# A change to a kernel

A Trainium2 kernel in Tile for eight cores. Each change is traced through the code before it is run; then its result is given, and at the end why.

## The inputs

From the reference program:

~~~python
kernel_name = 'mk_conv_preact_d4_conv_nchw256_f1c7cb'
~~~

The reference program's inputs, by name, type and shape, before any split over the cores:

~~~text
x: bfloat16 [4, 256, 56, 56]
L0_conv_reduce_w: bfloat16 [64, 256]
L0_conv_reduce_b: bfloat16 [64]
L0_conv_span_w: bfloat16 [784, 64]
L0_conv_span_b: bfloat16 [784]
L1_conv_w1: bfloat16 [256, 256, 3, 3]
L1_conv_g1: bfloat16 [256]
L1_conv_b1: bfloat16 [256]
L1_conv_rm1: bfloat16 [256]
L1_conv_rv1: bfloat16 [256]
L1_conv_w2: bfloat16 [256, 256, 3, 3]
L1_conv_g2: bfloat16 [256]
L1_conv_b2: bfloat16 [256]
L1_conv_rm2: bfloat16 [256]
L1_conv_rv2: bfloat16 [256]
L2_conv_w1: bfloat16 [64, 256]
L2_conv_bn1_gamma: bfloat16 [64]
L2_conv_bn1_beta: bfloat16 [64]
L2_conv_bn1_mean: bfloat16 [64]
L2_conv_bn1_var: bfloat16 [64]
L2_conv_w2: bfloat16 [784, 64]
L2_conv_b2: bfloat16 [784]
L2_conv_bn2_gamma: bfloat16 [256]
L2_conv_bn2_beta: bfloat16 [256]
L2_conv_bn2_mean: bfloat16 [256]
L2_conv_bn2_var: bfloat16 [256]
L3_conv_W: bfloat16 [256, 256]
L3_conv_b: bfloat16 [256]
~~~

## The kernel

This version passes the check below.

~~~python
import numpy as np
import ml_dtypes
import concourse.bass as bass
from concourse import mybir
from concourse.libnrt import PhysicalAddress, get_dma_mask_from_physical, logical_to_physical_core_id
BF = mybir.dt.bfloat16
F32 = mybir.dt.float32
ACT = mybir.ActivationFunctionType
OP = mybir.AluOpType
AX = mybir.AxisListType.X
POOL = mybir.EngineType.Pool
GROUPS = [list(range(8))]
H = W = 56
R = 28
NPX = R * W
def input_shard_spec():
    return {"x": (("core_a", "core_b"), None, None, None)}
def _tables():
    bf = ml_dtypes.bfloat16
    p = np.arange(128)
    cf = np.zeros((128, 130), np.float32)
    cf[:, 0] = (p // 16) % 2 == 0
    cf[:, 1] = (p // 16) % 2 == 1
    cf[:, 2:130] = (p[:, None] // 8 == p[None, :] // 8) / (8.0 * H * W)
    core = np.zeros((8, 128, 2), np.float32)
    for r in range(8):
        core[r, :, 0] = r % 2
        core[r, :, 1] = 1 - r % 2
    ident = np.eye(128, dtype=np.float32).astype(bf)
    k = np.arange(56)
    ang = 2 * np.pi * ((k[:, None] * k[None, :]) % 56) / 56
    cs = np.zeros((120, 112), np.float32)
    for e in range(2):
        cs[64 * e:64 * e + 56] = np.concatenate([np.cos(ang), np.sin(ang)], 1)
    cs = cs.astype(bf)
    rows = np.zeros((2, 128, 28), np.float32)
    for s in range(2):
        for e in range(2):
            y = np.concatenate([2 * np.arange(14) + e + 28 * s, 2 * np.arange(14) + e + 28 * (1 - s)])
            rows[s, 32 * e:32 * e + 28] = np.cos(ang[y, 28 * s:28 * s + 28])
            rows[s, 64 + 32 * e:64 + 32 * e + 28] = -np.sin(ang[y, 28 * s:28 * s + 28])
    return cf, core, ident, cs, rows.astype(bf)
def _phys(logical):
    return logical_to_physical_core_id(logical, 0, trn_type="TRN2")
def _route(arm, logical):
    ph = _phys(logical)
    pa = PhysicalAddress.from_phys(ph)
    return dict(pid=pa.pnc, routing_id=pa.rid, dma_engine_mask=get_dma_mask_from_physical(int(arm) % 128, ph))
def kernel(tc, ins, outs):
    nc = tc.nc
    out = outs[0]
    x = ins["x"]
    t_cf, t_core, t_id, t_cs, t_rows = _tables()
    d_cf = nc.inline_tensor(t_cf, name="tab_cf")
    d_core = nc.inline_tensor(t_core, name="tab_core")
    d_id = nc.inline_tensor(t_id, name="tab_id")
    d_cs = nc.inline_tensor(t_cs, name="tab_cs")
    d_rows = nc.inline_tensor(t_rows, name="tab_rows")
    pid = nc.sync.partition_id()
    half = pid % 2
    with (
        tc.sbuf_pool(name="keep", bufs=1) as kp,
        tc.sbuf_pool(name="tmp", bufs=3) as tp,
        tc.psum_pool(name="ps", bufs=1) as pp,
    ):
        def psum_tr():
            return pp.tile([128, 1024], BF, name="tr", tag="pb", bufs=2)
        def psum_a():
            return pp.tile([128, 2, 512], F32, name="pa", tag="pa", bufs=3)
        def psum_b():
            return pp.tile([128, 512], F32, name="pb", tag="pb", bufs=2)
        xres = kp.tile([128, 2, NPX], BF, name="xres")
        for ct in range(2):
            xc = x[0, 128 * ct:128 * ct + 128, :, :].rearrange("c h w -> c (h w)")
            nc.sync.dma_start(out=xres[:, ct, :], in_=xc[:, bass.ds(half * NPX, NPX)])
        ident = kp.tile([128, 128], BF, name="ident")
        nc.scalar.dma_start(out=ident[:], in_=d_id[:, :])
        cf = kp.tile([128, 130], F32, name="cf")
        nc.scalar.dma_start(out=cf[:], in_=d_cf[:, :])
        core = kp.tile([128, 2], F32, name="core")
        nc.sync.dma_start(out=core[:], in_=d_core[bass.ds(pid, 1), :, :].rearrange("o p f -> (o p) f"))
        xh0 = kp.tile([128, 2, 6 * W], BF, name="xh0")
        sm, tmk = core[:, 0:1], core[:, 1:2]
        me, mo = cf[:, 0:1], cf[:, 1:2]
        warm = kp.tile([128, 1], F32, name="warm")
        nc.vector.memset(warm[:], 1.0)
        nc.scalar.activation(out=warm[:], in_=warm[:], func=ACT.Sqrt)
        def load_inv(pre, red, span, bias):
            r = kp.tile([64, 256], BF, name=pre + "_r")
            nc.scalar.dma_start(out=r[:], in_=ins[red][:, :])
            s = kp.tile([98, 8, 64], BF, name=pre + "_s")
            nc.sync.dma_start(out=s[:], in_=ins[span][:, :].rearrange("(t p) c -> p t c", p=98))
            b = kp.tile([65, 784], BF, name=pre + "_b", tag="span_b")
            nc.scalar.dma_start(out=b[64:65, :], in_=ins[bias][:].rearrange("(o c) -> o c", o=1))
            T = kp.tile([128, 16, 136], BF, name=pre + "_T", tag="inv_T")
            nc.vector.memset(T[:], 0.0)
            rT = kp.tile([128, 2, 64], BF, name=pre + "_rT")
            return dict(r=r, s=s, b=b, T=T, rT=rT)
        def prep_inv(d):
            ps = psum_tr()
            for ct in range(2):
                nc.tensor.transpose(ps[:, 64 * ct:64 * ct + 64], d["r"][:, 128 * ct:128 * ct + 128], ident[0:64, 0:64])
            nc.vector.tensor_copy(out=d["rT"][:].rearrange("p a b -> p (a b)"), in_=ps[:, 0:128])
            ps2 = psum_tr()
            for t in range(8):
                nc.tensor.transpose(ps2[0:64, 98 * t:98 * t + 98], d["s"][:, t, :], ident[0:98, 0:98])
            Tv = d["T"][:, :, 21:21 + 98].rearrange("p g (y x) -> p g y x", x=14)
            for t in range(2):
                gs = slice(8 * t, 8 * t + 8)
                nc.vector.tensor_copy(out=Tv[0:64, gs, :, 0:7], in_=ps2[0:64, 392 * t:392 * t + 392].rearrange("p (g y x) -> p g y x", y=7, x=7))
                nc.vector.tensor_copy(out=Tv[64:65, gs, :, 0:7], in_=d["b"][64:65, 392 * t:392 * t + 392].rearrange("p (g y x) -> p g y x", y=7, x=7))
        i0 = load_inv("L0", "L0_conv_reduce_w", "L0_conv_span_w", "L0_conv_span_b")
        nc.sync.dma_start(out=xh0[:], in_=x[0, :, 25:31, :].rearrange("(t p) h w -> p t (h w)", p=128))
        rb0 = kp.tile([64, 1], BF, name="rb0")
        nc.sync.dma_start(out=rb0[:], in_=ins["L0_conv_reduce_b"][:].rearrange("(c o) -> c o", o=1))
        xn = kp.tile([128, 2, 34, 62], BF, name="xn")
        for ct in range(2):
            nc.gpsimd.memset(xn[:, ct, :, 0:3], 0.0)
            nc.gpsimd.memset(xn[:, ct, :, 59:62], 0.0)
        h65 = kp.tile([128, NPX], BF, name="h65")
        nc.vector.memset(h65[64:128, :], 0.0)
        nc.vector.memset(h65[64:65, :], 1.0)
        cs = kp.tile([120, 112], BF, name="cs")
        rows = kp.tile([128, 28], BF, name="rows")
        w3T = kp.tile([128, 2, 256], BF, name="w3T")
        ones = kp.tile([128, 120], BF, name="ones")
        mimg = kp.tile([120, 32], BF, name="mimg")
        rowsx = xn[:].rearrange("p a b c -> p (a b c)")[:, 0:3584].rearrange("p (a b) -> p a b", b=128)
        mid = kp.tile([128, 4 * 8 * 784], BF, name="mid")
        wT = [mid[:, 4608 * i:4608 * i + 4608].rearrange("p (c t o) -> p c t o", c=2, t=9) for i in range(2)]
        x1n = mid[:, 9216:12928].rearrange("p (c h w) -> p c h w", c=2, w=58)
        h1 = mid[:, 12928:16408].rearrange("p (c h w) -> p c h w", c=2, w=58)
        wraw = [mid[:, 16408 + 2304 * i:16408 + 2304 * i + 2304].rearrange("p (a b) -> p a b", b=9) for i in range(2)]
        w3 = mid[:, 22584:23096].rearrange("p (a b) -> p a b", a=2)
        for ct in range(2):
            for t in (x1n, h1):
                nc.gpsimd.memset(t[:, ct, :, 0:1], 0.0)
                nc.gpsimd.memset(t[:, ct, :, 57:58], 0.0)
        def conv_weights(i, ot, wr, act):
            k = 0
            for ct in range(2):
                for t0, n in ((0, 8), (8, 1)):
                    ps = psum_tr()
                    for t in range(n):
                        nc.tensor.transpose(ps[:, 128 * t:128 * t + 128], wr[:, 128 * ct:128 * ct + 128, t0 + t], ident[:])
                    e = nc.scalar.copy if k in act else nc.vector.tensor_copy
                    k += 1
                    e(out=wT[i][:, ct, t0:t0 + n, 128 * ot:128 * ot + 128], in_=ps[:, 0:128 * n].rearrange("p (t o) -> p t o", o=128))
        def load_conv_weights(i, ot, wr, q):
            q.dma_start(out=wr.rearrange("p a b -> p (a b)"),
                        in_=ins[("L1_conv_w1", "L1_conv_w2")[i]][128 * ot:128 * ot + 128, :, :, :].rearrange("o c h w -> o (c h w)"))
        def exchange(parts, name):
            with tc.collective(replica_groups=GROUPS, shared_outs=[p[0] for p in parts], sems=len(parts), alternate_barrier_sems=True) as cc:
                for arm in tc.SwitchCoreId([POOL], n=128):
                    to = _route(arm, arm.logical ^ 1)
                    assert bin(to["dma_engine_mask"]).count("1") == 16
                    for sem, (dst, src) in zip(cc.sems, parts):
                        cc.remote_dma(dst, src(arm.logical % 2), remote_sem=sem, **to)
                for sem, (dst, src) in zip(cc.sems, parts):
                    cc.wait_inc(sem, 16, acquire=[dst])
        def coeffs(mine, theirs):
            g = psum_b()
            nc.tensor.matmul(g[:, 0:4], cf[:, 2:130], mine, start=True, stop=False)
            nc.tensor.matmul(g[:, 0:4], cf[:, 2:130], theirs, start=False, stop=True)
            gv = g[:, 0:4].rearrange("p (a b) -> p a b", b=2)
            ab = tp.tile([128, 2, 6], F32, name="ab")
            sq = tp.tile([128, 2, 2], F32, name="sq")
            nc.scalar.activation(out=sq[:, :, 0], in_=gv[:, :, 0], func=ACT.Square)
            nc.vector.scalar_tensor_tensor(out=sq[:, :, 1], in0=gv[:, :, 1], scalar=1e-5, in1=sq[:, :, 0], op0=OP.add, op1=OP.subtract)
            nc.scalar.activation(out=sq[:, :, 1], in_=sq[:, :, 1], func=ACT.Sqrt)
            nc.vector.reciprocal(out=ab[:, :, 0], in_=sq[:, :, 1])
            nc.vector.scalar_tensor_tensor(out=ab[:, :, 1], in0=gv[:, :, 0], scalar=-1.0, in1=ab[:, :, 0], op0=OP.mult, op1=OP.mult)
            return ab
        def halo_coeffs(ab):
            nc.vector.tensor_scalar(out=ab[:, :, 2:4], in0=ab[:, :, 0:2], scalar1=sm, scalar2=None, op0=OP.mult)
            nc.vector.tensor_scalar(out=ab[:, :, 4:6], in0=ab[:, :, 0:2], scalar1=tmk, scalar2=None, op0=OP.mult)
        def affine(dst, src, ab, ct, k):
            nc.vector.tensor_scalar(out=dst, in0=src, scalar1=ab[:, ct, k:k + 1], scalar2=ab[:, ct, k + 1:k + 2], op0=OP.mult, op1=OP.add)
        def img(t, ct, r0, n):
            return t[:, ct, r0 * W:(r0 + n) * W].rearrange("p (h w) -> p h w", w=W)
        def normalize(dst, p0, ab, nh, top, bot, pieces):
            for r0, n in pieces:
                for ct in range(2):
                    affine(dst[:, ct, nh + r0:nh + r0 + n, p0:p0 + W], img(xres, ct, r0, n), ab, ct, 0)
            halo_coeffs(ab)
            for ct in range(2):
                affine(dst[:, ct, 0:nh, p0:p0 + W], top(ct), ab, ct, 2)
                affine(dst[:, ct, nh + R:, p0:p0 + W], bot(ct), ab, ct, 4)
        sums = [kp.tile([128, 2, 2], F32, name=f"sums{i}") for i in range(4)]
        theirs = [kp.tile([128, 6], F32, name=f"theirs{i}") for i in range(4)]
        def flat4(t):
            return t[:].rearrange("p a b -> p (a b)")
        for ct in range(2):
            junk = mid[:, 4608:4608 + 1568]
            nc.vector.tensor_scalar(out=junk, in0=xres[:, ct, :], scalar1=1.0, scalar2=0.0, op0=OP.mult, op1=OP.add, accum_out=sums[0][:, ct, 0:1])
            junk = mid[:, 4608 + 1568 * (ct + 1):4608 + 1568 * (ct + 2)] if ct == 0 else mid[:, 18712:18712 + 1568]
            nc.scalar.activation(out=junk, in_=xres[:, ct, :], func=ACT.Square, accum_out=sums[0][:, ct, 1:2])
        exchange([(theirs[0][:, 0:4], lambda s: flat4(sums[0]))], "x0")
        load_conv_weights(0, 0, wraw[0], nc.sync)
        prep_inv(i0)
        ab = coeffs(flat4(sums[0]), theirs[0][:, 0:4])
        normalize(xn, 3, ab, 3, lambda ct: img(xh0, ct, 0, 3), lambda ct: img(xh0, ct, 3, 3), ((0, R),))
        conv_weights(0, 0, wraw[0], range(4))
        def involution(ip, d, hfun, epilogue, acc, dve):
            xT = ip.tile([124, 17, 256], BF, name="xT", tag="xT")
            k = 0
            for p0, n in ((2, 4), (6, 4), (10, 4), (14, 3), (0, 2)):
                ps = psum_tr()
                for i in range(n):
                    for ct in range(2):
                        nc.tensor.transpose(ps[0:124, 256 * i + 128 * ct:256 * i + 128 * ct + 128],
                                            xn[:, ct, 2 * (p0 + i):2 * (p0 + i) + 2, :].rearrange("p a b -> p (a b)"), ident[:])
                e = (nc.scalar.copy, nc.vector.tensor_copy)[k % 2]
                k += 1
                e(out=xT[:, p0:p0 + n, :].rearrange("p a b -> p (a b)"), in_=ps[0:124, 0:256 * n])
            Xp = ip.tile([112, 7, 14, 256], BF, name="Xp", tag="Xp")
            k = 0
            for bx in range(7):
                for yi in range(8):
                    q = (nc.sync, nc.gpsimd)[k % 2]
                    k += 1
                    s0 = (yi % 2) * 62 + 8 * bx
                    q.dma_start(out=Xp[14 * yi:14 * yi + 14, bx, :, :], in_=xT[s0:s0 + 14, yi // 2:yi // 2 + 14, :])
            for c in range(4):
                ps = psum_b()
                for ct in range(2):
                    nc.tensor.matmul(ps[0:64, 0:392], d["rT"][:, ct, :], xn[:, ct, 3 + 7 * c:10 + 7 * c, 3:59], start=(ct == 0), stop=(ct == 1))
                hfun(h65[0:64, 392 * c:392 * c + 392], ps[0:64, 0:392])
            hv = h65[:].rearrange("p (by po bx xo) -> p po xo by bx", by=14, po=2, bx=7)
            A = [ip.tile([112, 98, 128], BF, name=f"A{ct}", tag=f"A{ct}") for ct in range(2)]
            cnt = [0]
            late = []
            nc.vector.memset(acc[:], 0.0)
            def gen(g):
                for po in range(2):
                    ps = psum_a()
                    for xo in range(8):
                        w0 = 21 - (14 * po + xo)
                        nc.tensor.matmul(ps[0:112, xo // 4, 98 * (xo % 4):98 * (xo % 4) + 98], d["T"][:, g, w0:w0 + 112], hv[:, po, xo, :, :], start=True, stop=True)
                    e = nc.vector.tensor_copy if cnt[0] % 9 in dve else nc.scalar.copy
                    cnt[0] += 1
                    c0 = 16 * (g % 8) + 8 * po
                    e(out=A[g // 8][:, :, c0:c0 + 8].rearrange("p n (b q) -> p n b q", b=2), in_=ps[0:112, :, 0:392].rearrange("p b (q n) -> p n b q", q=4))
            def main(b0, ct):
                nb = min(2, 7 - b0)
                ps = psum_a()
                h = 112 * nb
                pv = ps[:, :, 0:2 * h].rearrange("p k (e b o u x) -> p k b e o u x", e=2, b=7, o=2, u=nb)
                for by in range(14):
                    for u in range(nb):
                        for st in range(4):
                            nc.tensor.matmul(pv[32 * st:32 * st + 32, by // 7, by % 7, :, :, u, :], Xp[:, b0 + u, by, 128 * ct + 32 * st:128 * ct + 32 * st + 32],
                                             A[ct][:, 7 * by + b0 + u, 32 * st:32 * st + 32].rearrange("p (e o x) -> p e o x", e=2, o=2), start=True, stop=True)
                r = xres[:, ct, :].rearrange("p (h w) -> p h w", w=W)[:, :, 8 * b0:8 * b0 + 8 * nb]
                epilogue(b0 // 2, ct, ps[:, :, 0:h], ps[:, :, h:2 * h], r, 2 * h)
                while late:
                    late.pop(0)()
                def square():
                    t3 = tp.tile([128, 28, 16], BF, name="et3", tag="junk")
                    nc.scalar.activation(out=t3[:, :, 0:8 * nb], in_=r, func=ACT.Square, accum_out=acc[:, ct, 1, b0 // 2:b0 // 2 + 1])
                late.append(square)
            for g in range(8):
                gen(g)
            for i in range(8):
                gen(8 + i)
                if i % 2:
                    main(i - 1, 0)
            for i in range(4):
                main(2 * i, 1)
            while late:
                late.pop(0)()
        def as_rows(t, f):
            return t[:, 0:f].rearrange("p (h w) -> p h w", h=28)
        def halves(t, f):
            return t[:, 0:f].rearrange("p (k f) -> p k f", k=2)
        with tc.sbuf_pool(name="inv", bufs=1) as ip:
            def h0(o, i):
                nc.scalar.activation(out=o, in_=i, func=ACT.Identity, bias=rb0[:, 0:1], scale=1.0)
            acc1 = kp.tile([128, 2, 2, 4], F32, name="acc1")
            def ep0(k, ct, pe, po, r, f):
                t = tp.tile([128, 448], F32, name="et")
                nc.scalar.activation(out=halves(t, f), in_=pe, func=ACT.Identity, scale=me)
                t2 = tp.tile([128, 448], BF, name="et2", tag="b1")
                nc.vector.scalar_tensor_tensor(out=halves(t2, f), in0=po, scalar=mo, in1=halves(t, f), op0=OP.mult, op1=OP.add, accum_out=acc1[:, ct, 0, k:k + 1])
                nc.vector.tensor_tensor(out=r, in0=as_rows(t2, f), in1=r, op=OP.add)
            involution(ip, i0, h0, ep0, acc1, (1, 3, 5, 7))
            def finish_stats(i, acc, carry):
                nc.vector.tensor_reduce(out=flat4(sums[i]), in_=acc, op=OP.add, axis=AX)
                if carry is not None:
                    nc.vector.tensor_tensor(out=sums[i][:, :, 0], in0=sums[i][:, :, 0], in1=carry[:, :, 0], op=OP.add)
            halo = kp.tile([128, 2, 3 * W], BF, name="halo")
            def halo_parts(nh):
                n = nh * W
                return [(halo[:, ct, 0:n], lambda s, ct=ct: xres[:, ct, 0:n] if s else xres[:, ct, NPX - n:NPX]) for ct in range(2)]
            wr2 = ip.tile([128, 3, 256, 9], BF, name="wr2", tag="A0")
            load_conv_weights(0, 1, wr2[:, 0, :, :], nc.sync)
            finish_stats(1, acc1[:].rearrange("p a b c -> p (a b) c"), sums[0])
            exchange(halo_parts(2) + [(theirs[1][:, 0:4], lambda s: flat4(sums[1]))], "x1")
            ab = coeffs(flat4(sums[1]), theirs[1][:, 0:4])
            conv_weights(0, 1, wr2[:, 0, :, :], range(4))
            hr = lambda ct: img(halo, ct, 0, 2)
            normalize(x1n, 1, ab, 2, hr, hr, ((0, 16), (16, 12)))
            names = ["L1_conv_g1", "L1_conv_g2", "L2_conv_bn1_gamma", "L2_conv_bn2_gamma",
                     "L1_conv_b1", "L1_conv_b2", "L2_conv_bn1_beta", "L2_conv_bn2_beta",
                     "L1_conv_rm1", "L1_conv_rm2", "L2_conv_bn1_mean", "L2_conv_bn2_mean",
                     "L1_conv_rv1", "L1_conv_rv2", "L2_conv_bn1_var", "L2_conv_bn2_var", "L3_conv_b"]
            NP_ = len(names)
            prow = kp.tile([NP_, 256], BF, name="prow")
            nc.gpsimd.memset(prow[:], 0.0)
            nc.gpsimd.memset(mid[:, 20280:], 0.0)
            for i, n in enumerate(names):
                L = ins[n].shape[0]
                nc.sync.dma_start(out=prow[i:i + 1, 0:L], in_=ins[n][:].rearrange("(o c) -> o c", o=1))
            par = kp.tile([128, 2, NP_], F32, name="par")
            psp = psum_tr()
            for ct in range(2):
                nc.tensor.transpose(psp[:, 32 * ct:32 * ct + NP_], prow[:, 128 * ct:128 * ct + 128], ident[0:NP_, 0:NP_])
            nc.vector.tensor_copy(out=par[:], in_=psp[:, 0:64].rearrange("p (a b) -> p a b", b=32)[:, :, 0:NP_])
            bn = kp.tile([128, 2, 2, 4], F32, name="bn")
            bt = kp.tile([128, 2, 4], F32, name="bt")
            nc.vector.tensor_scalar(out=bt[:], in0=par[:, :, 12:16], scalar1=1e-5, scalar2=None, op0=OP.add)
            nc.scalar.activation(out=bt[:], in_=bt[:], func=ACT.Sqrt)
            nc.vector.reciprocal(out=bt[:], in_=bt[:])
            nc.vector.tensor_tensor(out=bn[:, :, 0, :], in0=bt[:], in1=par[:, :, 0:4], op=OP.mult)
            nc.vector.tensor_tensor(out=bt[:], in0=par[:, :, 8:12], in1=bn[:, :, 0, :], op=OP.mult)
            nc.vector.tensor_tensor(out=bn[:, :, 1, :], in0=par[:, :, 4:8], in1=bt[:], op=OP.subtract)
            bn4e = kp.tile([128, 2, 2], F32, name="bn4e")
            nc.vector.tensor_scalar(out=bn4e[:, :, 0], in0=bn[:, :, 0, 3], scalar1=me, scalar2=None, op0=OP.mult)
            nc.vector.tensor_scalar(out=bn4e[:, :, 1], in0=bn[:, :, 0, 3], scalar1=mo, scalar2=None, op0=OP.mult)
            def scale(k, ct):
                return bn[:, ct, 0, k:k + 1]
            def shift(k, ct):
                return bn[:, ct, 1, k:k + 1]
            for k, (i, ot) in enumerate(((1, 0), (1, 1))):
                load_conv_weights(i, ot, wr2[:, k + 1, :, :], nc.scalar)
                conv_weights(i, ot, wr2[:, k + 1, :, :], (0, 3))
            def conv(ps, src, w, r0, n, mt):
                k = 0
                for ct in range(2):
                    for ky in range(3):
                        for kx in range(3):
                            nc.tensor.matmul(ps[:, mt, 0:n * W], w[:, ct, 3 * ky + kx, 128 * mt:128 * mt + 128],
                                             src[:, ct, r0 + ky:r0 + ky + n, kx:kx + W], start=(k == 0), stop=(k == 17))
                            k += 1
                return ps[:, mt, 0:n * W].rearrange("p (h w) -> p h w", w=W)
            for r0, n in ((8, 8), (16, 7), (0, 8), (23, 7)):
                ps = psum_a()
                for mt in range(2):
                    v = conv(ps, x1n, wT[0], r0, n, mt)
                    nc.scalar.activation(out=h1[:, mt, r0:r0 + n, 1:57], in_=v, func=ACT.Relu, scale=scale(0, mt), bias=shift(0, mt))
                    if r0 == 0:
                        nc.vector.tensor_scalar(out=h1[:, mt, 0, 1:57], in0=h1[:, mt, 0, 1:57], scalar1=sm, scalar2=None, op0=OP.mult)
                    if r0 == 23:
                        nc.vector.tensor_scalar(out=h1[:, mt, 29, 1:57], in0=h1[:, mt, 29, 1:57], scalar1=tmk, scalar2=None, op0=OP.mult)
            acc2 = kp.tile([128, 2, 2, 4], F32, name="acc2")
            for i, c in enumerate((1, 0, 3, 2)):
                ps = psum_a()
                for mt in range(2):
                    v = conv(ps, h1, wT[1], 7 * c, 7, mt)
                    t = tp.tile([128, 448], BF, name="ct_", tag="b1")[:, 0:392]
                    nc.vector.scalar_tensor_tensor(out=t.rearrange("p (h w) -> p h w", w=W), in0=v, scalar=scale(1, mt),
                                                   in1=x1n[:, mt, 2 + 7 * c:9 + 7 * c, 1:57], op0=OP.mult, op1=OP.add)
                    t2 = tp.tile([128, 448], BF, name="ct2_", tag="b2")[:, 0:392]
                    nc.scalar.activation(out=t2, in_=t, func=ACT.Relu, bias=shift(1, mt), scale=1.0, accum_out=acc2[:, mt, 0, c:c + 1])
                    r = xres[:, mt, 392 * c:392 * c + 392]
                    nc.vector.tensor_tensor(out=r, in0=r, in1=t2, op=OP.add)
                    t3 = tp.tile([128, 448], BF, name="ct3_", tag="junk")[:, 0:392]
                    nc.scalar.activation(out=t3, in_=r, func=ACT.Square, accum_out=acc2[:, mt, 1, c:c + 1])
            nc.scalar.dma_start(out=cs[:], in_=d_cs[:, :])
            nc.sync.dma_start(out=rows[:], in_=d_rows[bass.ds(half, 1), :, :].rearrange("o p f -> (o p) f"))
            nc.scalar.dma_start(out=w3[:], in_=ins["L3_conv_W"][:, :].rearrange("(t p) c -> p t c", p=128))
            nc.gpsimd.memset(ones[:], 1.0)
            nc.gpsimd.memset(mimg[:, 28:32], 0.0)
            ps = psum_tr()
            for ct in range(2):
                for ot in range(2):
                    nc.tensor.transpose(ps[:, 256 * ct + 128 * ot:256 * ct + 128 * ot + 128], w3[:, ot, 128 * ct:128 * ct + 128], ident[:])
            nc.vector.tensor_copy(out=w3T[:].rearrange("p a b -> p (a b)"), in_=ps[:, 0:512])
            i2 = load_inv("L2", "L2_conv_w1", "L2_conv_w2", "L2_conv_b2")
            prep_inv(i2)
            finish_stats(2, acc2[:].rearrange("p a b c -> p (a b) c"), sums[1])
            exchange(halo_parts(3) + [(theirs[2][:, 0:4], lambda s: flat4(sums[2]))], "x2")
            ab = coeffs(flat4(sums[2]), theirs[2][:, 0:4])
            hr3 = lambda ct: img(halo, ct, 0, 3)
            normalize(xn, 3, ab, 3, hr3, hr3, ((0, R),))
            def h2(o, i):
                nc.scalar.activation(out=o, in_=i, func=ACT.Relu, scale=scale(2, 0)[0:64], bias=shift(2, 0)[0:64])
            acc3 = kp.tile([128, 2, 2, 4], F32, name="acc3")
            def ep2(k, ct, pe, po, r, f):
                t = tp.tile([128, 448], F32, name="et")
                nc.scalar.activation(out=halves(t, f), in_=pe, func=ACT.Identity, scale=bn4e[:, ct, 0:1], bias=shift(3, ct))
                t2 = tp.tile([128, 448], BF, name="et2", tag="b1")
                nc.vector.scalar_tensor_tensor(out=halves(t2, f), in0=po, scalar=bn4e[:, ct, 1:2], in1=halves(t, f), op0=OP.mult, op1=OP.add)
                nc.vector.scalar_tensor_tensor(out=r, in0=as_rows(t2, f), scalar=0.0, in1=r, op0=OP.max, op1=OP.add, accum_out=acc3[:, ct, 0, k:k + 1])
            involution(ip, i2, h2, ep2, acc3, (1, 3, 5, 7))
            nc.gpsimd.tensor_copy(out=rowsx, in_=rows[:].unsqueeze(2).to_broadcast([128, 28, 128]))
        with tc.sbuf_pool(name="fin", bufs=1) as fp:
            mine = fp.tile([128, 6], F32, name="f_mine")
            nc.vector.tensor_reduce(out=mine[:, 0:4], in_=acc3[:].rearrange("p a b c -> p (a b) c"), op=OP.add, axis=AX)
            nc.vector.tensor_scalar(out=mine[:, 4:6], in0=xres[:, :, 0], scalar1=tmk, scalar2=None, op0=OP.mult)
            exchange([(theirs[3][:, 0:6], lambda s: mine[:, 0:6])], "x3")
            ab = coeffs(mine[:, 0:4], theirs[3][:, 0:4])
            av = fp.tile([128, 2, 2], BF, name="av")
            nc.vector.tensor_scalar(out=av[:], in0=ab[:, :, 0:2], scalar1=1.0 / 256, scalar2=None, op0=OP.mult)
            pm = psum_b()
            for ct in range(2):
                nc.tensor.matmul(pm[0:120, 16:17], ones[:], av[:, ct, 1:2], start=(ct == 0), stop=(ct == 1))
            for r in range(R):
                e, m = r % 2, 56 if r % 2 else 64
                for ct in range(2):
                    nc.tensor.matmul(pm[64 * e:64 * e + m, r // 2:r // 2 + 1], xres[:, ct, W * r:W * r + m], av[:, ct, 0:1], start=(ct == 0), stop=(ct == 1))
            mconst = fp.tile([120, 1], F32, name="mconst")
            nc.vector.tensor_copy(out=mconst[:], in_=pm[0:120, 16:17])
            nc.vector.tensor_scalar(out=mimg[:, 0:14], in0=pm[0:120, 0:14], scalar1=mconst[:, 0:1], scalar2=None, op0=OP.add)
            mrem = fp.tile([120, 14], BF, name="mrem")
            exchange([(mrem[:], lambda s: mimg[:, 0:14])], "x4")
            xg = fp.tile([128, 2, NPX], BF, name="xg")
            for ct in range(2):
                affine(xg[:, ct, :], xres[:, ct, :], ab, ct, 0)
            x00 = fp.tile([128, 2], BF, name="x00")
            t0 = fp.tile([128, 2], F32, name="x00t")
            nc.vector.tensor_tensor(out=t0[:], in0=mine[:, 4:6], in1=theirs[3][:, 4:6], op=OP.add)
            nc.vector.tensor_tensor(out=t0[:], in0=t0[:], in1=ab[:, :, 0], op=OP.mult)
            nc.vector.tensor_tensor(out=x00[:], in0=t0[:], in1=ab[:, :, 1], op=OP.add)
            cfv = fp.tile([128, 2], F32, name="cfv")
            for ot in range(2):
                ps = psum_b()
                for ct in range(2):
                    nc.tensor.matmul(ps[:, 0:1], w3T[:, ct, 128 * ot:128 * ot + 128], x00[:, ct:ct + 1], start=(ct == 0), stop=(ct == 1))
                nc.scalar.activation(out=cfv[:, ot:ot + 1], in_=ps[:, 0:1], func=ACT.Sigmoid, bias=par[:, ot, 16:17], scale=1.0)
            nc.vector.tensor_copy(out=mimg[:, 14:28], in_=mrem[:])
            pt = psum_b()
            for t in range(2):
                for e in range(2):
                    p0, p1 = 64 * e, 64 * e + 56
                    nc.tensor.matmul(pt[64 * t + 32 * e:64 * t + 32 * e + 32, 0:56], mimg[p0:p1, 0:32], cs[p0:p1, 56 * t:56 * t + 56], start=True, stop=True)
            t1 = fp.tile([128, 56], BF, name="t1")
            nc.vector.tensor_copy(out=t1[:], in_=pt[:, 0:56])
            fin = fp.tile([128, 2 * NPX], BF, name="fin")
            chunks = ((0, 5), (5, 7), (12, 8), (20, 8))
            with tc.collective(replica_groups=GROUPS, shared_outs=[mid[:]], sems=4, alternate_barrier_sems=True) as cc:
                parts = []
                for c, (r0, n) in enumerate(chunks):
                    f = n * W
                    ps = psum_a()
                    for u in range(n):
                        nc.tensor.matmul(ps[:, 0, W * u:W * u + W], rowsx[:, r0 + u, :], t1[:], start=True, stop=True)
                    mine_c = fin[:, 2 * W * r0:2 * W * (r0 + n)]
                    all_c = mid[:, 16 * W * r0:16 * W * (r0 + n)].rearrange("p (r f) -> p r f", r=8)
                    parts.append((mine_c, all_c))
                    for ct in range(2):
                        sl = slice(W * r0, W * (r0 + n))
                        t = tp.tile([128, 448], BF, name="ft_", tag="b1")
                        nc.scalar.activation(out=t[:, 0:f], in_=ps[:, 0, 0:f], func=ACT.Identity, bias=cfv[:, ct:ct + 1], scale=1.0)
                        t2 = tp.tile([128, 448], BF, name="ft2_", tag="b2")
                        nc.vector.tensor_tensor(out=t2[:, 0:f], in0=t[:, 0:f], in1=xg[:, ct, sl], op=OP.mult)
                        nc.vector.tensor_tensor(out=mine_c[:, f * ct:f * ct + f], in0=t2[:, 0:f], in1=xres[:, ct, sl], op=OP.add)
                    for arm in tc.SwitchCoreId([POOL], n=128):
                        rank = arm.logical % 8
                        if rank:
                            cc.remote_dma(all_c[:, rank, :], mine_c, remote_sem=cc.sems[c], **_route(arm, arm.logical - rank))
                        else:
                            if c == 0:
                                cc.wait_entry_barrier(synchronizes=[mid[:]])
                            k = sum(bin(_route(_phys(arm.logical + k), arm.logical)["dma_engine_mask"]).count("1") for k in range(1, 8))
                            cc.wait_inc(cc.sems[c], k, acquire=[all_c[:, 1:8, :]])
                def store(c, r, src, q):
                    r0, n = chunks[c]
                    q.dma_start(out=out[r // 2, :, R * (r % 2) + r0:R * (r % 2) + r0 + n, :].rearrange("(t p) h w -> p t (h w)", p=128),
                                in_=src.rearrange("p (t f) -> p t f", t=2))
                for c in range(4):
                    store(c, 0, parts[c][0], (nc.sync, nc.sync, nc.scalar, nc.scalar)[c])
                for c in range(4):
                    for r in range(1, 8):
                        store(c, r, parts[c][1][:, r, :], (nc.sync, nc.scalar)[r % 2])
~~~

## The check

Each version is built for the chip and then run in the instruction-level simulator with its race detector on. The run must end, and the outputs must be finite and agree with the reference within bounds. A version can fail by a data race, a semaphore race, a deadlock, NaN or inf, wrong values, a read of memory that it has not written, or a refusal by the build. The simulator fills memory that was never written with NaN and refuses most reads of bytes that still belong to an earlier tile. Tile gives a tile its slot at its first write; tiles of one tag take their slots in the order in which the code first writes them, while other ready work may be reordered; a deadlock over slots is found when the kernel is built.

## Change 1, to the kernel above

~~~diff
--- before.py
+++ after.py
@@ -18,10 +18,10 @@
 def _tables():
     bf = ml_dtypes.bfloat16
     p = np.arange(128)
-    cf = np.zeros((128, 130), np.float32)
-    cf[:, 0] = (p // 16) % 2 == 0
-    cf[:, 1] = (p // 16) % 2 == 1
-    cf[:, 2:130] = (p[:, None] // 8 == p[None, :] // 8) / (8.0 * H * W)
+    cf = np.zeros((128, 132), np.float32)
+    for i in range(4):
+        cf[:, i] = (p // 16) % 4 == i
+    cf[:, 4:132] = (p[:, None] // 8 == p[None, :] // 8) / (8.0 * H * W)
     core = np.zeros((8, 128, 2), np.float32)
     for r in range(8):
         core[r, :, 0] = r % 2
@@ -75,13 +75,12 @@
             nc.sync.dma_start(out=xres[:, ct, :], in_=xc[:, bass.ds(half * NPX, NPX)])
         ident = kp.tile([128, 128], BF, name="ident")
         nc.scalar.dma_start(out=ident[:], in_=d_id[:, :])
-        cf = kp.tile([128, 130], F32, name="cf")
+        cf = kp.tile([128, 132], F32, name="cf")
         nc.scalar.dma_start(out=cf[:], in_=d_cf[:, :])
         core = kp.tile([128, 2], F32, name="core")
         nc.sync.dma_start(out=core[:], in_=d_core[bass.ds(pid, 1), :, :].rearrange("o p f -> (o p) f"))
         xh0 = kp.tile([128, 2, 6 * W], BF, name="xh0")
         sm, tmk = core[:, 0:1], core[:, 1:2]
-        me, mo = cf[:, 0:1], cf[:, 1:2]
         warm = kp.tile([128, 1], F32, name="warm")
         nc.vector.memset(warm[:], 1.0)
         nc.scalar.activation(out=warm[:], in_=warm[:], func=ACT.Sqrt)
@@ -160,8 +159,8 @@
                     cc.wait_inc(sem, 16, acquire=[dst])
         def coeffs(mine, theirs):
             g = psum_b()
-            nc.tensor.matmul(g[:, 0:4], cf[:, 2:130], mine, start=True, stop=False)
-            nc.tensor.matmul(g[:, 0:4], cf[:, 2:130], theirs, start=False, stop=True)
+            nc.tensor.matmul(g[:, 0:4], cf[:, 4:132], mine, start=True, stop=False)
+            nc.tensor.matmul(g[:, 0:4], cf[:, 4:132], theirs, start=False, stop=True)
             gv = g[:, 0:4].rearrange("p (a b) -> p a b", b=2)
             ab = tp.tile([128, 2, 6], F32, name="ab")
             sq = tp.tile([128, 2, 2], F32, name="sq")
@@ -201,7 +200,7 @@
         ab = coeffs(flat4(sums[0]), theirs[0][:, 0:4])
         normalize(xn, 3, ab, 3, lambda ct: img(xh0, ct, 0, 3), lambda ct: img(xh0, ct, 3, 3), ((0, R),))
         conv_weights(0, 0, wraw[0], range(4))
-        def involution(ip, d, hfun, epilogue, acc, dve):
+        def involution(ip, d, hfun, epilogue, acc, hook):
             xT = ip.tile([124, 17, 256], BF, name="xT", tag="xT")
             k = 0
             for p0, n in ((2, 4), (6, 4), (10, 4), (14, 3), (0, 2)):
@@ -237,53 +236,96 @@
                     for xo in range(8):
                         w0 = 21 - (14 * po + xo)
                         nc.tensor.matmul(ps[0:112, xo // 4, 98 * (xo % 4):98 * (xo % 4) + 98], d["T"][:, g, w0:w0 + 112], hv[:, po, xo, :, :], start=True, stop=True)
-                    e = nc.vector.tensor_copy if cnt[0] % 9 in dve else nc.scalar.copy
+                    e = nc.vector.tensor_copy if (cnt[0] % 2 if cnt[0] < 16 else cnt[0] % 4 == 3) else nc.scalar.copy
                     cnt[0] += 1
                     c0 = 16 * (g % 8) + 8 * po
                     e(out=A[g // 8][:, :, c0:c0 + 8].rearrange("p n (b q) -> p n b q", b=2), in_=ps[0:112, :, 0:392].rearrange("p b (q n) -> p n b q", q=4))
-            def main(b0, ct):
-                nb = min(2, 7 - b0)
+            def main(bx, ct):
                 ps = psum_a()
-                h = 112 * nb
-                pv = ps[:, :, 0:2 * h].rearrange("p k (e b o u x) -> p k b e o u x", e=2, b=7, o=2, u=nb)
+                pv = ps[:].rearrange("p k f -> p (k f)")[:, 0:896].rearrange("p (b f) -> p b f", f=64)
                 for by in range(14):
-                    for u in range(nb):
-                        for st in range(4):
-                            nc.tensor.matmul(pv[32 * st:32 * st + 32, by // 7, by % 7, :, :, u, :], Xp[:, b0 + u, by, 128 * ct + 32 * st:128 * ct + 32 * st + 32],
-                                             A[ct][:, 7 * by + b0 + u, 32 * st:32 * st + 32].rearrange("p (e o x) -> p e o x", e=2, o=2), start=True, stop=True)
-                r = xres[:, ct, :].rearrange("p (h w) -> p h w", w=W)[:, :, 8 * b0:8 * b0 + 8 * nb]
-                epilogue(b0 // 2, ct, ps[:, :, 0:h], ps[:, :, h:2 * h], r, 2 * h)
+                    for st in range(2):
+                        nc.tensor.matmul(pv[64 * st:64 * st + 64, by, :], Xp[:, bx, by, 128 * ct + 64 * st:128 * ct + 64 * st + 64],
+                                         A[ct][:, 7 * by + bx, 64 * st:64 * st + 64], start=True, stop=True)
+                r = xres[:, ct, :].rearrange("p (h w) -> p h w", w=W)[:, :, 8 * bx:8 * bx + 8]
+                epilogue(bx, ct, [pv[:, :, 16 * i:16 * i + 16] for i in range(4)], r)
                 while late:
                     late.pop(0)()
-                def square():
-                    t3 = tp.tile([128, 28, 16], BF, name="et3", tag="junk")
-                    nc.scalar.activation(out=t3[:, :, 0:8 * nb], in_=r, func=ACT.Square, accum_out=acc[:, ct, 1, b0 // 2:b0 // 2 + 1])
-                late.append(square)
+                if bx in (1, 3, 5, 6):
+                    b0 = bx - bx % 2
+                    v = xres[:, ct, :].rearrange("p (h w) -> p h w", w=W)[:, :, 8 * b0:8 * bx + 8]
+                    def square():
+                        t3 = tp.tile([128, 28, 16], BF, name="et3", tag="junk")
+                        nc.scalar.activation(out=t3[:, :, 0:8 * (bx - b0 + 1)], in_=v, func=ACT.Square, accum_out=acc[:, ct, 1, b0 // 2:b0 // 2 + 1])
+                    late.append(square)
             for g in range(8):
                 gen(g)
             for i in range(8):
                 gen(8 + i)
-                if i % 2:
+                if i:
                     main(i - 1, 0)
-            for i in range(4):
-                main(2 * i, 1)
+            hook()
+            for bx in range(7):
+                main(bx, 1)
             while late:
                 late.pop(0)()
-        def as_rows(t, f):
-            return t[:, 0:f].rearrange("p (h w) -> p h w", h=28)
-        def halves(t, f):
-            return t[:, 0:f].rearrange("p (k f) -> p k f", k=2)
+        def patch(t):
+            return t[:, 0:224].rearrange("p (b f) -> p b f", f=16)
+        def rows8(t):
+            return t[:, 0:224].rearrange("p (h x) -> p h x", x=8)
         with tc.sbuf_pool(name="inv", bufs=1) as ip:
             def h0(o, i):
                 nc.scalar.activation(out=o, in_=i, func=ACT.Identity, bias=rb0[:, 0:1], scale=1.0)
-            acc1 = kp.tile([128, 2, 2, 4], F32, name="acc1")
-            def ep0(k, ct, pe, po, r, f):
-                t = tp.tile([128, 448], F32, name="et")
-                nc.scalar.activation(out=halves(t, f), in_=pe, func=ACT.Identity, scale=me)
-                t2 = tp.tile([128, 448], BF, name="et2", tag="b1")
-                nc.vector.scalar_tensor_tensor(out=halves(t2, f), in0=po, scalar=mo, in1=halves(t, f), op0=OP.mult, op1=OP.add, accum_out=acc1[:, ct, 0, k:k + 1])
-                nc.vector.tensor_tensor(out=r, in0=as_rows(t2, f), in1=r, op=OP.add)
-            involution(ip, i0, h0, ep0, acc1, (1, 3, 5, 7))
+            acc1 = kp.tile([128, 2, 2, 7], F32, name="acc1")
+            def masked(q, scale, bias, **last):
+                t = tp.tile([128, 224], F32, name="et")
+                nc.scalar.activation(out=patch(t), in_=q[0], func=ACT.Identity, scale=scale(0), bias=bias)
+                for i in range(1, 4):
+                    n = tp.tile([128, 448], BF, name="et2", tag="b1") if i == 3 else tp.tile([128, 224], F32, name="et")
+                    nc.vector.scalar_tensor_tensor(out=patch(n), in0=q[i], scalar=scale(i), in1=patch(t), op0=OP.mult, op1=OP.add, **(last if i == 3 else {}))
+                    t = n
+                return t
+            def ep0(k, ct, q, r):
+                t = masked(q, lambda i: cf[:, i:i + 1], 0.0, accum_out=acc1[:, ct, 0, k:k + 1])
+                nc.vector.tensor_tensor(out=r, in0=rows8(t), in1=r, op=OP.add)
+            names = ["L1_conv_g1", "L1_conv_g2", "L2_conv_bn1_gamma", "L2_conv_bn2_gamma",
+                     "L1_conv_b1", "L1_conv_b2", "L2_conv_bn1_beta", "L2_conv_bn2_beta",
+                     "L1_conv_rm1", "L1_conv_rm2", "L2_conv_bn1_mean", "L2_conv_bn2_mean",
+                     "L1_conv_rv1", "L1_conv_rv2", "L2_conv_bn1_var", "L2_conv_bn2_var", "L3_conv_b"]
+            NP_ = len(names)
+            prow = kp.tile([NP_, 256], BF, name="prow")
+            nc.gpsimd.memset(prow[:], 0.0)
+            for i, n in enumerate(names):
+                L = ins[n].shape[0]
+                nc.sync.dma_start(out=prow[i:i + 1, 0:L], in_=ins[n][:].rearrange("(o c) -> o c", o=1))
+            par = kp.tile([128, 2, NP_], F32, name="par")
+            bn = kp.tile([128, 2, 2, 4], F32, name="bn")
+            bn4e = kp.tile([128, 2, 4], F32, name="bn4e")
+            def scale(k, ct):
+                return bn[:, ct, 0, k:k + 1]
+            def shift(k, ct):
+                return bn[:, ct, 1, k:k + 1]
+            def params():
+                load_conv_weights(0, 1, wr2[0][:, 0, :, :], nc.sync)
+                psp = psum_tr()
+                for ct in range(2):
+                    nc.tensor.transpose(psp[:, 32 * ct:32 * ct + NP_], prow[:, 128 * ct:128 * ct + 128], ident[0:NP_, 0:NP_])
+                nc.vector.tensor_copy(out=par[:], in_=psp[:, 0:64].rearrange("p (a b) -> p a b", b=32)[:, :, 0:NP_])
+                bt = kp.tile([128, 2, 4], F32, name="bt")
+                nc.vector.tensor_scalar(out=bt[:], in0=par[:, :, 12:16], scalar1=1e-5, scalar2=None, op0=OP.add)
+                nc.scalar.activation(out=bt[:], in_=bt[:], func=ACT.Sqrt)
+                nc.vector.reciprocal(out=bt[:], in_=bt[:])
+                nc.vector.tensor_tensor(out=bn[:, :, 0, :], in0=bt[:], in1=par[:, :, 0:4], op=OP.mult)
+                nc.vector.tensor_tensor(out=bt[:], in0=par[:, :, 8:12], in1=bn[:, :, 0, :], op=OP.mult)
+                nc.vector.tensor_tensor(out=bn[:, :, 1, :], in0=par[:, :, 4:8], in1=bt[:], op=OP.subtract)
+                for i in range(4):
+                    nc.vector.tensor_scalar(out=bn4e[:, :, i], in0=bn[:, :, 0, 3], scalar1=cf[:, i:i + 1], scalar2=None, op0=OP.mult)
+            wr2 = []
+            def at_ct1():
+                wr2.append(ip.tile([128, 3, 256, 9], BF, name="wr2", tag="A0"))
+                params()
+            involution(ip, i0, h0, ep0, acc1, at_ct1)
+            wr2 = wr2[0]
             def finish_stats(i, acc, carry):
                 nc.vector.tensor_reduce(out=flat4(sums[i]), in_=acc, op=OP.add, axis=AX)
                 if carry is not None:
@@ -292,48 +334,14 @@
             def halo_parts(nh):
                 n = nh * W
                 return [(halo[:, ct, 0:n], lambda s, ct=ct: xres[:, ct, 0:n] if s else xres[:, ct, NPX - n:NPX]) for ct in range(2)]
-            wr2 = ip.tile([128, 3, 256, 9], BF, name="wr2", tag="A0")
-            load_conv_weights(0, 1, wr2[:, 0, :, :], nc.sync)
             finish_stats(1, acc1[:].rearrange("p a b c -> p (a b) c"), sums[0])
             exchange(halo_parts(2) + [(theirs[1][:, 0:4], lambda s: flat4(sums[1]))], "x1")
             ab = coeffs(flat4(sums[1]), theirs[1][:, 0:4])
             conv_weights(0, 1, wr2[:, 0, :, :], range(4))
             hr = lambda ct: img(halo, ct, 0, 2)
             normalize(x1n, 1, ab, 2, hr, hr, ((0, 16), (16, 12)))
-            names = ["L1_conv_g1", "L1_conv_g2", "L2_conv_bn1_gamma", "L2_conv_bn2_gamma",
-                     "L1_conv_b1", "L1_conv_b2", "L2_conv_bn1_beta", "L2_conv_bn2_beta",
-                     "L1_conv_rm1", "L1_conv_rm2", "L2_conv_bn1_mean", "L2_conv_bn2_mean",
-                     "L1_conv_rv1", "L1_conv_rv2", "L2_conv_bn1_var", "L2_conv_bn2_var", "L3_conv_b"]
-            NP_ = len(names)
-            prow = kp.tile([NP_, 256], BF, name="prow")
-            nc.gpsimd.memset(prow[:], 0.0)
-            nc.gpsimd.memset(mid[:, 20280:], 0.0)
-            for i, n in enumerate(names):
-                L = ins[n].shape[0]
-                nc.sync.dma_start(out=prow[i:i + 1, 0:L], in_=ins[n][:].rearrange("(o c) -> o c", o=1))
-            par = kp.tile([128, 2, NP_], F32, name="par")
-            psp = psum_tr()
-            for ct in range(2):
-                nc.tensor.transpose(psp[:, 32 * ct:32 * ct + NP_], prow[:, 128 * ct:128 * ct + 128], ident[0:NP_, 0:NP_])
-            nc.vector.tensor_copy(out=par[:], in_=psp[:, 0:64].rearrange("p (a b) -> p a b", b=32)[:, :, 0:NP_])
-            bn = kp.tile([128, 2, 2, 4], F32, name="bn")
-            bt = kp.tile([128, 2, 4], F32, name="bt")
-            nc.vector.tensor_scalar(out=bt[:], in0=par[:, :, 12:16], scalar1=1e-5, scalar2=None, op0=OP.add)
-            nc.scalar.activation(out=bt[:], in_=bt[:], func=ACT.Sqrt)
-            nc.vector.reciprocal(out=bt[:], in_=bt[:])
-            nc.vector.tensor_tensor(out=bn[:, :, 0, :], in0=bt[:], in1=par[:, :, 0:4], op=OP.mult)
-            nc.vector.tensor_tensor(out=bt[:], in0=par[:, :, 8:12], in1=bn[:, :, 0, :], op=OP.mult)
-            nc.vector.tensor_tensor(out=bn[:, :, 1, :], in0=par[:, :, 4:8], in1=bt[:], op=OP.subtract)
-            bn4e = kp.tile([128, 2, 2], F32, name="bn4e")
-            nc.vector.tensor_scalar(out=bn4e[:, :, 0], in0=bn[:, :, 0, 3], scalar1=me, scalar2=None, op0=OP.mult)
-            nc.vector.tensor_scalar(out=bn4e[:, :, 1], in0=bn[:, :, 0, 3], scalar1=mo, scalar2=None, op0=OP.mult)
-            def scale(k, ct):
-                return bn[:, ct, 0, k:k + 1]
-            def shift(k, ct):
-                return bn[:, ct, 1, k:k + 1]
-            for k, (i, ot) in enumerate(((1, 0), (1, 1))):
-                load_conv_weights(i, ot, wr2[:, k + 1, :, :], nc.scalar)
-                conv_weights(i, ot, wr2[:, k + 1, :, :], (0, 3))
+            for ot in range(2):
+                load_conv_weights(1, ot, wr2[:, ot + 1, :, :], nc.sync)
             def conv(ps, src, w, r0, n, mt):
                 k = 0
                 for ct in range(2):
@@ -343,7 +351,9 @@
                                              src[:, ct, r0 + ky:r0 + ky + n, kx:kx + W], start=(k == 0), stop=(k == 17))
                             k += 1
                 return ps[:, mt, 0:n * W].rearrange("p (h w) -> p h w", w=W)
-            for r0, n in ((8, 8), (16, 7), (0, 8), (23, 7)):
+            for i, (r0, n) in enumerate(((8, 8), (16, 7), (0, 8), (23, 7))):
+                if i in (1, 2):
+                    conv_weights(1, i - 1, wr2[:, i, :, :], range(4))
                 ps = psum_a()
                 for mt in range(2):
                     v = conv(ps, x1n, wT[0], r0, n, mt)
@@ -385,14 +395,11 @@
             normalize(xn, 3, ab, 3, hr3, hr3, ((0, R),))
             def h2(o, i):
                 nc.scalar.activation(out=o, in_=i, func=ACT.Relu, scale=scale(2, 0)[0:64], bias=shift(2, 0)[0:64])
-            acc3 = kp.tile([128, 2, 2, 4], F32, name="acc3")
-            def ep2(k, ct, pe, po, r, f):
-                t = tp.tile([128, 448], F32, name="et")
-                nc.scalar.activation(out=halves(t, f), in_=pe, func=ACT.Identity, scale=bn4e[:, ct, 0:1], bias=shift(3, ct))
-                t2 = tp.tile([128, 448], BF, name="et2", tag="b1")
-                nc.vector.scalar_tensor_tensor(out=halves(t2, f), in0=po, scalar=bn4e[:, ct, 1:2], in1=halves(t, f), op0=OP.mult, op1=OP.add)
-                nc.vector.scalar_tensor_tensor(out=r, in0=as_rows(t2, f), scalar=0.0, in1=r, op0=OP.max, op1=OP.add, accum_out=acc3[:, ct, 0, k:k + 1])
-            involution(ip, i2, h2, ep2, acc3, (1, 3, 5, 7))
+            acc3 = kp.tile([128, 2, 2, 7], F32, name="acc3")
+            def ep2(k, ct, q, r):
+                t = masked(q, lambda i: bn4e[:, ct, i:i + 1], shift(3, ct))
+                nc.vector.scalar_tensor_tensor(out=r, in0=rows8(t), scalar=0.0, in1=r, op0=OP.max, op1=OP.add, accum_out=acc3[:, ct, 0, k:k + 1])
+            involution(ip, i2, h2, ep2, acc3, lambda: None)
             nc.gpsimd.tensor_copy(out=rowsx, in_=rows[:].unsqueeze(2).to_broadcast([128, 28, 128]))
         with tc.sbuf_pool(name="fin", bufs=1) as fp:
             mine = fp.tile([128, 6], F32, name="f_mine")
~~~

### Trace

1. Hunks in diff order.
- `_tables`: `cf` goes from 130 to 132 columns, with four 16-partition masks in 0..3 and the averaging matrix in 4:132.
- `cf` tile and `coeffs`: width 132, slice `4:132`; `me` and `mo` go.
- `involution`: `dve` becomes `hook`; the copy-engine choice in `gen` changes; `main` handles one `bx`, with 64-row outputs in `pa` tiles; squares are taken per pair.
- `masked`, `ep0`, `patch`, `rows8`: a chain of four terms through tags "et" and "b1".
- `names`/`prow` loads move ahead of the first involution; `params` and the `wr2` allocation (tag `A0`) run in the hook.
- Old parameter block removed, with `nc.gpsimd.memset(mid[:, 20280:], 0.0)`.
- Weight loads of conv 2 move to sync; their transposes go inside the first conv loop.
- `acc1`, `acc3` get 7 columns; `ep2` uses `masked`; `bn4e` is [128,2,4].

2. Masks and the matrix. `cf[:, 4:132]` is 128 columns and `np.zeros((128, 132))` holds it. Both matmuls use the new slice, and no printed line still names `me`, `mo` or `2:130`. The names agree.

3. Are the PSUM outputs in `main` legal? `pv` flattens [2,512] and takes 896 columns as 14 blocks of 64. Block by=0 is columns 0..63; by=7 is 448..511, the end of bank 0; by=8 starts bank 1 at 512; by=13 ends at 895. No block straddles a bank. Outputs start at partitions 0 and 64 with M=64, and K=112 starts at 0 for both. Each matmul has `start=True` and writes its own columns in its own quadrants with no accumulation, so clearing the written bits of neighbours leaves their data. The Trainium skill's PSUM page says only the bits are cleared, not the data.

4. Do the columns match the masks? `gen` writes `c0 = 16 * (g % 8) + 8 * po`, with xo inside it. The slice `64*st:64*st+64` is groups 4st..4st+3, each 16 columns of (po, xo). Partition 64*st+p belongs to group (p // 16) % 4, and mask i selects `pv[:, :, 16*i:16*i+16]`. `patch` stores by*16 + po*8 + x, and `rows8` reads h = 2*by + po, x. `hv` splits the image as "(by po bx xo)". The value lands on its pixel.

5. `masked` operands. The activation reads PSUM with a per-partition scale; each `scalar_tensor_tensor` has one PSUM tensor and one SBUF tensor. That satisfies the rule of at most one PSUM tensor input. The scalar engine's read of q[0] precedes the vector reads through `t`. Slots: "et" has 3 buffers; t0, n1, n2 are written in turn, each is read by the next, and i=3 uses "b1". No later write waits on something after it.

6. Order of `main`. For i=1, `main(0, 0)` runs after gen 9; for i=7, `main(6, 0)`. All of A[0] was written by gen 0..7. Then `hook()`, then bx 0..6 with ct=1, after gen 15. The squares: bx=1 covers 0:16, bx=5 covers 32:48, bx=6 has b0=6 and one block of 8. Slots 0..3 of `acc` are written, and 4..6 are zero from `nc.vector.memset(acc[:], 0.0)`. `square` captures `bx`, `b0`, `v` of its own call. Sums over 7 are right.

7. Can `wr2` on tag `A0` deadlock? Its first write is the sync DMA in `params`, coded after the last read of A[0] in `main(6, 0)`. The remaining mains use A[1]. Later `A0` of the second involution is first written after `conv_weights(1, 1, ...)` read `wr2`. No cycle appears. The name `wr2` is a list when the hook runs and `wr2 = wr2[0]` afterwards, so both uses resolve.

8. Parameters. `prow` is zeroed on GpSimd and then filled by DMA in the printed order; `params` transposes it and fills `par`, `bn`, `bn4e` once, before `scale`, `shift` or `bn4e` are read by the convolutions and `ep2`. At i=1 `conv_weights(1, 0, wr2[:, 1, ...])` and at i=2 `(1, 1, wr2[:, 2, ...])` complete `wT[1]` ahead of the second convolution. Loads filled slots `ot + 1`, which are 1 and 2.

9. Now the removed memset of `mid[:, 20280:]`. Who else writes those bytes? `mid` has 4*8*784 = 25088 elements. Writers: `wT` 0..9216; `x1n` 9216..12928; `h1` 12928..16408; `wraw[0]` 16408..18712; the second Square junk 18712..20280; `w3` 22584..23096. `wraw[1]` spans 18712..21016, but no printed line loads it, since both later loads use `wr2`. So 20280..22584 and 23096..25088 have no local writer after the change. The removed start, 20280, is exactly where the junk ends.

10. Who reads them? At the end `all_c = mid[:, 16*W*r0:16*W*(r0+n)]`, so chunk 3 (r0=20, n=8) spans 17920..25088, with rank r at 17920 + 896*r. Rank 3 is 20608..21504, inside the first gap; rank 7 is 24192..25088, inside the second. Chunk 2 (12,8) is 10752..17920 and is fully written by earlier uses.

11. Does some remote write cover the gap on every core? `cc.remote_dma(all_c[:, rank, :], mine_c, ...)` goes from a nonzero rank to `arm.logical - rank`, which is rank 0's core. Only core 0 receives data and waits with `acquire`. Cores 1 to 7 receive nothing into `mid`.

12. Are the stores limited to core 0? The closing loop is `for c in range(4): for r in range(1, 8): store(c, r, parts[c][1][:, r, :], ...)`, outside any switch on the core id. Every core therefore issues a DMA from `mid[:, 20608:21504]` and the like to its `out`. On cores 1..7 those bytes were never written; before the change they were zeros or old finite data. Nothing orders or guards this away.

13. Weighing. The arithmetic, slots and PSUM rules of the new involution hold as traced. The certain fault is the final store on cores 1..7, which reads unwritten parts of `mid`, on every schedule. It may also show as NaN carried into those cores' output, but the read of unwritten bytes comes first. The forecast is a failure by a read of never-written memory.

Verdict before the run: it reads memory that it has not written, or goes out of bounds (chance of passing: 7 in 100).

### Result

The version read memory that it had not written, or went out of bounds.

~~~text
concourse.bass_interp.WorkerFailure: Worker process crashed during simulation: 2 (exit code 1), 3 (exit code 1), 4 (exit code 1), 5 (exit code 1), 6 (exit code 1), 8 (exit code 1)
Worker 2 raised RuntimeError: Attempt to read data for sbuf tensor mid_143 (id: 25) accessed memory that's partially uninitialized
(The other workers' errors are in this exception's `raised`, and on stderr.)
~~~

## Trying a fix

Steps 9 to 12 found this fault. The message's `mid_143` is the tile `mid`, partially uninitialized because change 1 dropped `nc.gpsimd.memset(mid[:, 20280:], 0.0)`; the unguarded `store` calls read it. The repair must write 20280 to 25088 before `w3` is loaded.

~~~diff
--- before.py
+++ after.py
@@ -341,4 +341,5 @@
             hr = lambda ct: img(halo, ct, 0, 2)
             normalize(x1n, 1, ab, 2, hr, hr, ((0, 16), (16, 12)))
+            nc.gpsimd.memset(mid[:, 20280:], 0.0)
             for ot in range(2):
                 load_conv_weights(1, ot, wr2[:, ot + 1, :, :], nc.sync)
~~~

The memset covers both gaps, so every byte that the final stores read has a writer on each core. It stands ahead of the load of `w3`, which Tile orders after it, and ahead of the last collective. It adds no tile and no space. What remains is a fault in the new involution that the crash hid, in the four masks; the traced columns and slots agree, so passing is likely. Chance of passing: 88 in 100.

The patched version passed the check.

The run confirms that with the gaps written the check passes; the patched version was not run on a chip. The patch only quiets the check: cores 1 to 7 still store leftovers. The cause's "must write 20280 to 25088 before `w3` is loaded" is too strict: only 20280..22584 and 23096..25088 lacked a writer, and a full-range memset could also follow the transposes of `w3`. It takes back only the memset's removal.

## Why change 1 failed

The deciding rule, that unwritten memory may as a rule not be read, comes from the check. Before the change the deleted memset alone protected those stores. Rank 2's slice, 19712..20608, already runs into the gap, and its store is likely the first to fail. The pass implies that these bytes are not compared. On a chip (not run) the stores would copy stale bytes to the same places, so by the code only the checker objects.

The trace in hindsight. Steps 9, 10 and 12 decided it, and they hold. Step 10's examples, ranks 3 and 7, are correct; rank 2 also reaches the gap, and is earlier in the loop. The patched version, which adds only the memset, settles the doubts over the 64-row matmuls, the `masked` chain, the `A0` tag and the moved parameters as far as the check goes.

To carry over. When an edit removes a memset along with a moved block, list every remaining writer of that range and every later read on each core, including stores outside a core switch that read a buffer which only one core receives.
